# A change to a kernel

A Trainium2 kernel in raw Bass. Each change is traced through the code before it is run; then its result is given, and at the end why.

## The inputs

From the reference program:

~~~python
kernel_name = 'mk_seq_preln_d1_jaxref_r2_746ca2'
~~~

The reference program's inputs, by name, type and shape:

~~~text
L0_attn_x: float32 [8, 1024, 512]
L0_attn_w_qkv: float32 [512, 1536]
L0_attn_wo: float32 [512, 512]
L0_attn_lambda_q1: float32 [32]
L0_attn_lambda_q2: float32 [32]
L0_attn_lambda_k1: float32 [32]
L0_attn_lambda_k2: float32 [32]
L0_attn_norm_w: float32 [16, 32]
L0_ffn_fast_b: float32 [16, 16]
L0_ffn_w_fc: float32 [2048, 512]
L0_ffn_w_proj: float32 [512, 2048]
L0_ffn_u: float32 [2048, 16]
L0_ffn_v: float32 [16, 512]
L0_ffn_gate: float32 []
~~~

## The kernel

This version passes the check below. Parts that the changes do not touch are left out, as marked.

~~~python
import numpy as np
import concourse.bass as bass
from concourse import mybir
from contextlib import ExitStack
F32 = mybir.dt.float32
FR = mybir.dt.float32r
BF16 = mybir.dt.bfloat16
I32 = mybir.dt.int32
ALU = mybir.AluOpType
ACT = mybir.ActivationFunctionType
AX = mybir.AxisListType
B, S, E, H, HD = 8, 1024, 512, 16, 32
HID, RANK = 2048, 16
NP = H // 2
G = 16 * NP
# ... lines 16 to 36 stand in the diff
    return min(12 + P // 4 * 4 + (0, 0, 2, 3)[P % 4], 4 * NC)
def turn_at(P, d):
# ... lines 39 to 48 stand in the diff
    qsc = nc.dram_tensor("q_scratch", [2, 4, 8, 3, 16, S], F32, kind="Internal").ap()
    ksc = nc.dram_tensor("k_scratch", [2, 4, 8, 3, 16, S], F32, kind="Internal").ap()
    vsc = nc.dram_tensor("v_scratch", [2, NP, 128, 8, 64], F32, kind="Internal").ap()
    out_rows = out.rearrange("b s e -> (b s) e")
    with ExitStack() as top:
        ps = top.enter_context(nc.psum_tensor("ps", [128, 8, 512], F32))
        def sem(name):
            return top.enter_context(nc.semaphore(name))
        def sbuf(ctx, name, shape, dt=F32):
            return ctx.enter_context(nc.sbuf_tensor(name, shape, dt))
        ident = sbuf(top, "ident", [128, 128])
        small = sbuf(top, "small", [128, 64])
        ind = sbuf(top, "ind", [128, 8])
# ... lines 62 to 66 left out
        g1 = top.enter_context(ExitStack())
# ... lines 68 to 89 left out
        wqh = sbuf(g1, "wqh", [128, 4, 3 * E], FR)
        wql = sbuf(g1, "wql", [128, 4, 3 * E], FR)
        xth = sbuf(g1, "xth", [128, 2, 4, 512], FR)
        xtl = sbuf(g1, "xtl", [128, 2, 4, 512], FR)
# ... lines 94 to 96 left out
        with ExitStack() as al:
# ... lines 98 to 102 left out
            on1 = sbuf(al, "on1", [128, 128])
# ... lines 104 to 109 left out
            fo = sbuf(al, "fo", [128, 4, E])
        with ExitStack() as al:
            wst = sbuf(al, "wst", [128, 4, 3 * E])
# ... lines 113 to 119 stand in the diff
        woh = sbuf(g1, "woh", [128, 4, E], FR)
        wol = sbuf(g1, "wol", [128, 4, E], FR)
        rl = sbuf(g1, "rl", [128, 2, E])
        ot = sbuf(g1, "ot", [128, E])
        sq = sbuf(g1, "sq", [128, E])
        on = sbuf(g1, "on", [128, E])
        oth = sbuf(g1, "oth", [128, 4, 128], FR)
        otl = sbuf(g1, "otl", [128, 4, 128], FR)
        xr = sbuf(g1, "xr", [128, E])
        ones = sbuf(g1, "ones", [128, 32])
# ... lines 130 to 134 left out
        rs = sbuf(g1, "rs", [128, 16])
        ln_t = sbuf(g1, "ln_t", [128, 24])
        nmx = sbuf(g1, "nmx", [128, 28])
        ms = sbuf(g1, "ms", [128, 3, 16])
# ... lines 139 to 145 stand in the diff
        s_stg = [sem(f"s_stg{k}") for k in range(2)]
        s_vsg = [sem(f"s_vsg{k}") for k in range(2)]
        s_ring = [sem(f"s_ring{k}") for k in range(RING)]
        s_shift = [sem(f"s_shift{k}") for k in range(RING)]
        s_va = [sem(f"s_va{k}") for k in range(RING)]
        s_vb = [sem(f"s_vb{k}") for k in range(RING)]
# ... lines 152 to 155 left out
        s_pool, s_cst, s_wh, s_wl, s_woh, s_wol, s_lame, s_lamv = (
            sem(n) for n in ("s_pool", "s_cst", "s_wh", "s_wl", "s_woh", "s_wol", "s_lame", "s_lamv"))
        s_lnv, s_lna = sem("s_lnv"), sem("s_lna")
        s_xt, s_xth, s_xtl, s_tile, s_qh, s_ql, s_qx, s_v, s_flv, s_flp = (
            sem(n) for n in ("s_xt", "s_xth", "s_xtl", "s_tile", "s_qh", "s_ql", "s_qx", "s_v", "s_flv", "s_flp"))
        s_sc, s_exp, s_add, s_pv, s_gpe, s_gdve = (
            sem(n) for n in ("s_sc", "s_exp", "s_add", "s_pv", "s_gpe", "s_gdve"))
        s_sum, s_rln, s_rex, s_pt, s_ot, s_tr, s_raw, s_osq, s_ssq, s_rmln, s_rmex, s_on, s_oth, s_otl, s_owo, s_x2v = (
            sem(n) for n in ("s_sum", "s_rln", "s_rex", "s_pt", "s_ot", "s_tr", "s_raw", "s_osq", "s_ssq", "s_rmln",
                             "s_rmex", "s_on", "s_oth", "s_otl", "s_owo", "s_x2v"))
# ... lines 166 to 188 left out
        def gpsimd_program(e):
            e.memset(ident[:], 0.0).then_inc(s_pool, 1)
            e.memset(ind[:], 1.0).then_inc(s_pool, 1)
            e.memset(eps5, 1e-5).then_inc(s_pool, 1)
            e.memset(eps6, 1e-6).then_inc(s_pool, 1)
            e.wait_ge(s_pool, 4)
            e.affine_select(out=ident[:], in_=ident[:], compare_op=ALU.not_equal, fill=1.0, base=0,
                            pattern=[[-1, 128]], channel_multiplier=1).then_inc(s_pool, 1)
            e.affine_select(out=ind[:], in_=ind[:], compare_op=ALU.is_ge, fill=0.0, base=0, pattern=[[-16, 8]],
                            channel_multiplier=1).then_inc(s_pool, 1)
# ... lines 199 to 217 stand in the diff
            e.dma_start(xin[:], x_chunk(C)).then_inc(s_x, 16)
        def sync_store_qk(e, b, c, i):
            m, Q = TILES[i], (2 * b + c) * 8 + i
# ... lines 221 to 223 left out
            if c == 0 and b >= 2:
                last = (b - 2) * NP + 2 * (m % 4)
                e.wait_ge(s_ring[last % 2], 64 * (last // 2 + 1))
                e.wait_ge(s_ring[(last + 1) % 2], 64 * ((last + 1) // 2 + 1))
# ... lines 228 to 230 left out
        def sync_store_v(e, b, c, st):
            t, V = 4 * c + st, (2 * b + c) * 4 + st
            e.wait_ge(s_v, V + 1)
            if b >= 2 and t in (0, 4):
                last = (b - 1) * NP - 1
# ... lines 236 to 239 left out
        def sync_store(e, T):
            C, i = divmod(T, 12)
            if i < 8:
                sync_store_qk(e, C // 2, C % 2, i)
            else:
                sync_store_v(e, C // 2, C % 2, i - 8)
# ... lines 246 to 261 left out
        def sync_load_v(e, P, half):
            b, q = divmod(P, NP)
            r, t0 = P % RING, 4 * half
            V = (2 * b + half) * 4 + 3
            e.wait_ge(s_vsg[1], 16 * (V // 2 + 1))
            e.wait_ge(s_vsg[0], 16 * ((V - 1) // 2 + 1))
            if P >= RING:
                e.wait_ge(s_pv, 16 * (P - RING) + 16)
            e.dma_start(vst[:, r, t0:t0 + 4, :], vsc[b % 2, q, :, t0:t0 + 4, :]).then_inc((s_vb if half else s_va)[r], 16)
# ... lines 271 to 288 left out
        def sync_low_rank(e):
# ... lines 290 to 292 left out
            e.wait_ge(s_pool, 9)
# ... lines 294 to 296 left out
            for q4 in range(4):
                e.dma_start(vrep[32 * q4:32 * q4 + 16, :], v).then_inc(s_fb, 16)
        def sync_post(e, X, d):
            if not 0 <= X < NPAIR:
                return
            b, p = divmod(X, NP)
            if d == 13:
# ... lines 304 to 310 stand in the diff
        def sync_posts(e, P, d):
            for a in range(3, 0, -1):
                sync_post(e, P - a, 8 * (a - 1) + d)
        def sync_rows(e, n):
            e.wait_ge(s_x2, 16 * NP * (n // 2 + 1))
            if n >= 2:
                e.wait_ge(s_res, 4 * (n - 1))
            else:
                e.wait_ge(s_pv, NSLOT - 3 + n)
                e.wait_ge(s_add, n_add(NPAIR - 1, 1, 4 + n))
            e.dma_start(x2[:, n % 2, :, :], x2d[n * 512:(n + 1) * 512, :].rearrange("(t p) e -> p t e", p=128)) \
                .then_inc(s_x2l[n % 2], 16)
        def sync_out(e, n, rt):
            e.wait_ge(s_res, 4 * n + rt + 1)
            rows = n * 512 + rt * 128
            e.dma_start(out_rows[rows:rows + 128, :], fo[:, rt, :]).then_inc(s_out[rt], 16)
        def sync_program(e):
# ... lines 328 to 337 left out
            e.dma_start(wos, wo.rearrange("(k p) n -> p k n", p=128)).then_inc(s_wo, 16)
# ... lines 339 to 344 left out
            sync_load_v(e, 0, 0)
            sync_load_v(e, 0, 1)
            sync_shift(e, 0)
# ... lines 348 to 361 stand in the diff
                        sync_weights(e, 0)
                        sync_weights(e, 1)
                    if d == 1 and P == NPAIR - NP + 1:
                        sync_low_rank(e)
# ... lines 366 to 378 stand in the diff
                        sync_out(e, n - 1, rt)
# ... lines 380 to 385 left out
        def pe_turn(e, C, k, bk):
            e.wait_ge(s_lnv, 16 * (C + 1))
            for st in range(4):
                t = e.transpose(ps[:, bk, st * 128:(st + 1) * 128], xin[:, st, k * 128:(k + 1) * 128], ident[:])
            t.then_inc(s_xt, 1)
        def tile_read(e, T):
            C, i = divmod(T, 12)
            if i < 8:
                e.wait_ge(s_ql, 8 * C + i + 1)
            else:
                e.wait_ge(s_v, 4 * C + i - 7)
        def pe_tile(e, T, bk, n0, n1):
            C, i = divmod(T, 12)
            if n0 == 0 and T == 0:
                e.wait_ge(s_wl, 4)
            for n in range(n0, n1):
                k, part = divmod(n, 3)
                if i == 0 and part == 0:
                    e.wait_ge(s_xtl, 4 * C + k + 1)
                w = (wqh, wql, wqh)[part]
                xx = (xth, xth, xtl)[part][:, C % 2]
                if i < 8:
                    m0 = TILES[i] * 128
                    t = e.matmul(ps[:, bk, :], w[:, k, m0:m0 + 128], xx[:, k, :], start=(n == 0), stop=(n == 11))
                else:
                    st = i - 8
                    t = e.matmul(ps[:, bk, :], xx[:, k, st * 128:(st + 1) * 128], w[:, k, 2 * E:3 * E],
# ... lines 413 to 429 stand in the diff
        def pe_shift(e, flag, P):
            r, base_pe, base_dve = P % RING, 33 * P, 34 * P
            with e.If(flag > 0):
                e.wait_ge(s_ring[r], 64 * (P // RING + 1))
                if P:
                    e.wait_ge(s_exp, n_half(16 * (P - 1) + 11, 0))
                else:
                    e.wait_ge(s_v, 8)
                for i in range(32):
                    sl, st = i // 8, i % 8
                    rows = slice(64 * (sl // 2), 64 * (sl // 2) + 48)
# ... lines 441 to 451 left out
        def pe_score(e, P, k, c):
            gg, j, t, r = 16 * P + k, k // 8, k % 8, P % RING
# ... lines 454 to 461 left out
            for hh in range(2):
                rows = slice(64 * hh, 64 * hh + ROWS)
# ... lines 464 to 466 left out
        def pe_pv(e, gg):
            P, k = divmod(gg, 16)
            j, t, r, sl = k // 8, k % 8, P % RING, gg % NPB
            e.wait_ge(s_exp, n_half(gg, 1))
            if k == 0:
                e.wait_ge(s_va[r], 16 * (P // RING + 1))
# ... lines 473 to 528 stand in the diff
                                     stop=(kk == 3 and i == 2))
                if d == 15:
                    t.then_inc(s_owo, 1)
        def pe_posts(e, P, d):
            for a in range(3, 0, -1):
                pe_post(e, P - a, 8 * (a - 1) + d)
        def pe_up(e, n, i):
            bf, uu = n % 2, n * 16 + i
            bk = 4 + uu % 2
# ... lines 538 to 544 stand in the diff
            if i == 0:
# ... lines 546 to 599 left out
        def pe_ternary(e, i, m):
            u4 = 4 * i + m
            e.wait_ge(s_tern, u4 + 1)
            if u4:
                e.wait_ge(s_tt, u4)
            else:
                tile_read(e, 24 * B - 1)
            for k in range(4):
                t = e.transpose(ps[:, 6, k * 128:(k + 1) * 128], tt[:, (4 * m + k) * 128:(4 * m + k + 1) * 128], ident[:])
            t.then_inc(s_ttr, 1)
        def pe_low_rank_factors(e):
            e.wait_ge(s_exp, 2 * NSLOT)
# ... lines 612 to 617 left out
            for k in range(4):
                t = e.transpose(ps[:, 0, k * 128:(k + 1) * 128], vrep[:, k * 128:(k + 1) * 128], ident[:])
            t.then_inc(s_w2p, 1)
# ... lines 621 to 628 stand in the diff
                             stop=True)
            t.then_inc(s_w2p, 1)
        def pe_row_scales(e):
            e.wait_ge(s_pool, 10)
# ... lines 633 to 636 left out
        def tensor_program(e):
            e.wait_ge(s_pool, 7)
            for k in range(4):
                pe_turn(e, 0, k, k)
            for T in range(24):
# ... lines 642 to 647 left out
                if 6 <= i < 10:
                    k = i - 6
                    if C:
                        e.wait_ge(s_xtl, 4 * C + k + 1)
# ... lines 652 to 654 left out
            flag = load_flag(e, 0)
            pe_shift(e, flag, 0)
            pe_score(e, 0, 0, 0)
            for P in range(NPAIR):
# ... lines 659 to 713 stand in the diff
            pe_post(e, NPAIR - 1, 3)
# ... lines 715 to 740 left out
        def act_turn(e, C, k, bk):
            e.wait_ge(s_xt, 4 * C + k + 1)
            if C >= 2 and k == 0:
                e.wait_ge(s_tile, 12 * (C - 1))
            e.activation(xth[:, C % 2, k, :], ps[:, bk, :], ACT.Copy).then_inc(s_xth, 1)
        def act_tile(e, T, bk):
            C, i = divmod(T, 12)
            e.wait_ge(s_tile, T + 1)
            if i < 8:
                Q = C * 8 + i
                if Q < 16:
                    if Q == 0:
                        e.wait_ge(s_wl, 4)
                    if Q >= STG:
                        stored(e, Q - STG)
                        e.wait_ge(s_qx, Q - STG + 1)
                elif Q >= 18:
                    stored(e, Q - 2)
                    e.wait_ge(s_qx, Q - 1)
                e.activation(stage(Q)[:, 0, :], ps[:, bk, :], ACT.Copy).then_inc(s_qh, 1)
            else:
                V = 4 * C + i - 8
                if V >= 2:
                    e.wait_ge(s_vsg[V % 2], 16 * (V // 2))
                e.activation(vsg[:, V % 2, :], ps[:, bk, :], ACT.Copy, scale=TINY).then_inc(s_v, 1)
        def act_exp(e, P, k, c):
            gg = 16 * P + k
            sl = gg % NPB
            e.wait_ge(s_sc, n_half(gg, c))
            if c == 0:
# ... lines 771 to 778 stand in the diff
            e.activation(pr[:, sl, c, :, :], ps[:, 2 * c:2 * c + 2, :], ACT.Exp, scale=SCALE).then_inc(s_exp, 1)
        def act_sum_ln(e, X, j):
# ... lines 781 to 787 stand in the diff
        def act_post(e, X, d, half):
            if not 0 <= X < NPAIR:
                return
# ... lines 791 to 811 stand in the diff
                e.activation(oth[:], on[:].rearrange("p (k n) -> p k n", k=4), ACT.Copy).then_inc(s_oth, 1)
        def act_posts(e, P, d, half):
# ... lines 814 to 822 left out
        def act_ternary(e, i, m):
            u4 = 4 * i + m
            e.wait_ge(s_ttr, u4 + 1)
            if u4 == 0:
                e.wait_ge(s_xtl, 4 * NC)
            if u4 == 16:
                stored(e, 8 * NC - 1)
                stored(e, 8 * NC - 2)
            dst = tT[:, :, u4 * 128:(u4 + 1) * 128] if i < 4 else tP[:, 4 * m:4 * m + 4, (i - 4) * 128:(i - 3) * 128]
            e.activation(dst, ps[:, 6, :].rearrange("p (k n) -> p k n", k=4), ACT.Copy).then_inc(s_tt, 1)
# ... lines 833 to 845 left out
        def scalar_program(e):
# ... lines 847 to 866 left out
            for P in range(NPAIR):
                w, more = P // 4, 3 * P + 24 < 24 * B
                tile = P - (NPAIR - NP)
                for d in range(8):
# ... lines 871 to 877 left out
                    if P % 4 == 0 and d == 6 and w + 3 < NC:
                        act_ln(e, w + 3, mv, ln_t, rs)
# ... lines 880 to 900 stand in the diff
            e.wait_ge(s_ttr, 32)
            vps = ps[:, 0, :].rearrange("p (k n) -> p k n", k=4)
            e.activation(vth[:, :, 0:96], vps[:, :, 0:96], ACT.Copy)
            e.activation(vtl[:, :, 96:128], vps[:, :, 96:128], ACT.Copy).then_inc(s_vta, 1)
# ... lines 905 to 917 stand in the diff
                    e.wait_ge(s_up, uu + 1)
# ... lines 919 to 980 left out
        def dve_turn(e, C, k, bk):
            e.wait_ge(s_xth, 4 * C + k + 1)
            e.tensor_tensor(xtl[:, C % 2, k, :], ps[:, bk, :], xth[:, C % 2, k, :], ALU.subtract).then_inc(s_xtl, 1)
        def dve_low(e, T, bk):
            C, i = divmod(T, 12)
            if i < 8:
                Q = C * 8 + i
                e.wait_ge(s_qh, Q + 1)
                e.tensor_tensor(stage(Q)[:, 1, :], ps[:, bk, :], stage(Q)[:, 0, :], ALU.subtract).then_inc(s_ql, 1)
        def dve_bound(e, T):
            C, i = divmod(T, 12)
            if i < 8:
                Q, col = C * 8 + i, (C % 2) * 8 + TILES[i]
                e.wait_ge(s_qh, Q + 1)
                if C >= 2 and i == 0:
                    e.wait_ge(s_flv, 6 * (C // 2 - 1) + 2)
                e.tensor_reduce(nmx[:, col:col + 1], stage(Q)[:, 0, :], AX.X, ALU.max, apply_absolute_value=True) \
                    .then_inc(s_qx, 1)
        def dve_flag(e, b, n):
            if n == 0:
                e.wait_ge(s_qx, 16 * (b + 1))
                e.tensor_tensor(nmx[:, 16:24], nmx[:, 0:8], nmx[:, 8:16], ALU.max).then_inc(s_flv, 1)
                e.wait_ge(s_flv, 6 * b + 1)
                if b:
                    e.wait_ge(s_flp, 2 * b - 1)
# ... lines 1006 to 1017 stand in the diff
        def dve_shift(e, flag, P):
            base_pe, base_dve = 33 * P, 34 * P
            with e.If(flag > 0):
                e.wait_ge(s_flv, 6 * (P // NP + 1))
# ... lines 1022 to 1028 left out
                e.tensor_scalar(mh[:, 0, :], ps[0:32, 0, 0:128], -1.0, None, ALU.mult).then_inc(s_gdve, 1)
                e.wait_ge(s_gdve, base_dve + 33)
                e.scalar_tensor_tensor(out=mh[:, 1, :], in0=ps[0:32, 0, 0:128], scalar=-1.0, in1=mh[:, 0, :], op0=ALU.mult,
                                       op1=ALU.subtract).then_inc(s_gdve, 1)
            with e.Else():
# ... lines 1034 to 1059 stand in the diff
                    e.wait_ge(s_tr, X)
                e.scalar_tensor_tensor(out=ot[:], in0=ps[:, 5, :], scalar=neglam, in1=rl[:, 1, :], op0=ALU.mult,
# ... lines 1062 to 1083 stand in the diff
                                       op1=ALU.add).then_inc(s_x2v, 1)
        def dve_posts(e, P, d, half):
            for a in range(3, 0, -1):
                dve_post(e, P - a, 8 * (a - 1) + d, half)
        def dve_sum(e, X):
            e.wait_ge(s_rex, 2 * X + 1)
            e.wait_ge(s_pv, 16 * X + 8)
            e.tensor_tensor(rl[:, 0, :], ps[:, 4, :], rl[:, 0, :], ALU.mult).then_inc(s_pt, 1)
        def n_scale(i):
            return 7 * i + max(i - 4, 0)
        def dve_ternary_scale(e, i):
            fc, c = i < 4, n_scale(i)
            sc, c0, n = (scf, 4 * i, 4) if fc else (scp, i - 4, 1)
            cols = slice(c0, c0 + n)
# ... lines 1098 to 1133 left out
        def vector_program(e):
# ... lines 1135 to 1159 left out
            for T in range(24):
# ... lines 1161 to 1171 left out
                if T in (20, 21, 22):
                    dve_flag(e, 0, T - 20)
            e.wait_ge(s_woh, 1)
# ... lines 1175 to 1201 stand in the diff
                        if tile >= 0 and (d, half) in ((5, 1), (6, 0)):
                            for a in range(2):
# ... lines 1204 to 1206 left out
                        dve_add(e, P, 2 * d + half)
                        if q == NP - 1 and P + 1 < NPAIR and (d, half) == (4, 0):
# ... lines 1209 to 1216 stand in the diff
                e.tensor_scalar(fbm[:, t8, :], fba[:], ind[:, t8:t8 + 1], None, ALU.mult)
            e.wait_ge(s_w2p, 1)
            e.wait_ge(s_sum, 2 * NPAIR)
            e.tensor_copy(ut[:].rearrange("p g n -> p (g n)"), ps[:, 1, 0:256]).then_inc(s_w2v, 1)
# ... lines 1221 to 1228 stand in the diff
                            ALU.subtract).then_inc(s_vtv, 2)
# ... lines 1230 to 1236 left out
            dve_low_rank_weights(e, 3)
            for n in range(6, 11):
# ... lines 1239 to 1250 stand in the diff
                    e.wait_ge(s_rb, uu + 1)
                    if uu >= 2:
                        e.wait_ge(s_hh, uu - 1)
                    e.tensor_tensor(sb2[:, uu % 2, :], rb[:, uu % 2, :], rb[:, uu % 2, :], ALU.mult).then_inc(s_sb, 1)
                    e.wait_ge(s_hh, uu + 1)
# ... lines 1256 to 1262 stand in the diff
                    if i in (1, 2) and n:
                        for rt in (2 * i - 2, 2 * i - 1):
# ... lines 1265 to 1280 left out
        def dve_low_rank(e, n):
            e.wait_ge(s_za, 2 * (n + 1))
            e.tensor_tensor(zt[64:96, n % 2, :], ps[64:96, 6, :], zq[64:96, :], ALU.subtract).then_inc(s_zv, 1)
            e.tensor_copy(zt[96:128, n % 2, :], ps[96:128, 6, :]).then_inc(s_zv, 1)
# ... lines 1285 to 1322 left out
~~~

## The check

Each version is built for the chip and then run in the instruction-level simulator with its race detector on. The run must end, and the outputs must be finite and agree with the reference within bounds. A version can fail by a data race, a semaphore race, a deadlock, NaN or inf, wrong values, a read of memory that it has not written, or a refusal by the build. The simulator fills memory that was never written with NaN and refuses most reads of bytes that still belong to an earlier tile. The race detector takes semaphore waits and drains, with what follows from them, as order. Queue order serves between TensorE's matmuls and transposes, except in the row-tile case below; on another engine it does not order a compute instruction's write after an earlier compute instruction's read, whatever the distance. It also counts as data races, when nothing orders them, two engines on one PSUM bank and 32-partition quadrant, reads included; two matmuls from different row tiles of one tiling mode into one bank and quadrant; and two Pool instructions in which different Q7 cores both read or both write the same 16 partitions, the cores being counted from each operand's start partition. A wait on an engine's compute instruction covers its earlier compute instructions. Most reads of SBUF or PSUM bytes last written under another tensor's name are refused, padding included.

## Change 1, to the kernel above

~~~diff
--- before.py
+++ after.py
@@ -16,21 +16,23 @@
 SCALE = float(1.0 / np.sqrt(np.float32(HD)))
 LAMBDA_INIT = 0.8
 SAFE, TINY = 41.0, 2.0 ** -10
-RING, NPB = 2, 4
+RING, NPB = 2, 5
 NPAIR = B * NP
 NSLOT = 16 * NPAIR
 NC = 2 * B
 NB2 = B * S // 512
 TILES = (0, 4, 1, 5, 2, 6, 3, 7)
-PIECES = {0: (0, 0, 6), 1: (0, 6, 12), 2: (1, 0, 8), 3: (1, 8, 12), 4: (2, 0, 6), 5: (2, 6, 12)}
+SLOTS = (8, 4, 6, 6, 8, 4, 6, 6)
+TILE_BANK = (6, 7, 6)
+TERNARY = (0, 2, 3, 4)
 STG = 8
 ROWS = 50
 def n_half(gg, c):
     return 2 * gg + c + 1
 def n_add(P, j, t):
-    return (2 * P + j) * 7 + max(t, 1)
-def sum_bank(P, j):
-    return 3 if 2 * P + j == 2 * NPAIR - 1 else 7
+    return 13 * P + 6 * j + max(t, 1)
+def split_wo(X):
+    return 0 <= X and 3 * (X + 2) + 24 < 24 * B
 def tile_of(m):
     return 2 * m if m < 4 else 2 * (m - 4) + 1
 def turned(P):
@@ -39,10 +41,10 @@
     C, r = P // 4 + 3, P % 4
     if C >= NC or r == 0:
         return None
-    if d == 6:
-        return C, r, 4
-    if d == 2 and r == 1:
-        return C, 0, 5
+    if d == 7:
+        return C, (0, 2, 3)[r - 1]
+    if d == 0 and r == 2:
+        return C, 1
     return None
 def build(nc, x, wqkv, wo, lq1, lq2, lk1, lk2, norm_w, fast_b, w_fc, w_proj, u, v, gate, out):
     x2d = nc.dram_tensor("x2_scratch", [B * S, E], F32, kind="Internal").ap()
@@ -113,7 +115,7 @@
         with ExitStack() as al:
             stp = sbuf(al, "stp", [128, STG, 2, 512], FR)
         pr = sbuf(g1, "pr", [128, NPB, 2, 2, 512])
-        acc = sbuf(g1, "acc", [128, 2, 2 * S])
+        acc = sbuf(g1, "acc", [128, 2 * S])
         qst = sbuf(g1, "qst", [128, RING, 2, S], FR)
         kst = sbuf(g1, "kst", [128, RING, 2, S], FR)
         vst = sbuf(g1, "vst", [128, RING, 8, 64])
@@ -139,7 +141,7 @@
         nfl = sbuf(g1, "nfl", [8, 8])
         fl = sbuf(g1, "fl", [1, 1], I32)
         lam = on[:, 0:4 * HD].rearrange("p (a d) -> p a d", a=4)
-        wos = acc[:, 0, :].rearrange("p (k n) -> p k n", k=4)
+        wos = acc[:].rearrange("p (k n) -> p k n", k=4)
         s_small, s_x, s_wo, s_xr, s_x2 = (sem(n) for n in ("s_small", "s_x", "s_wo", "s_xr", "s_x2"))
         s_w = [sem(f"s_w{k}") for k in range(4)]
         s_stp = [sem(f"s_stp{k}") for k in range(STG)]
@@ -199,19 +201,12 @@
             e.wait_ge(s_pool, 6)
             e.affine_select(out=ind[:], in_=ind[:], compare_op=ALU.is_ge, fill=0.0, base=15, pattern=[[16, 8]],
                             channel_multiplier=-1).then_inc(s_pool, 1)
-            for X in range(NPAIR):
-                if X == NPAIR - NP:
-                    for r in range(2):
-                        e.wait_ge(s_vsg[r], 16 * 2 * NC)
-                    e.memset(fba[:], 0.0).then_inc(s_pool, 1)
-                    e.memset(vrep[:], 0.0).then_inc(s_pool, 1)
-                if X == NPAIR - 1:
-                    e.wait_ge(s_sum, 2 * NPAIR)
-                    e.memset(on1[:], 1.0).then_inc(s_pool, 1)
-                e.wait_ge(s_raw, X + 1)
-                if X:
-                    e.wait_ge(s_ssq, X)
-                e.tensor_tensor(sq[:], on[:], on[:], ALU.mult).then_inc(s_osq, 1)
+            for r in range(2):
+                e.wait_ge(s_vsg[r], 16 * 2 * NC)
+            e.memset(fba[:], 0.0).then_inc(s_pool, 1)
+            e.memset(vrep[:], 0.0).then_inc(s_pool, 1)
+            e.wait_ge(s_sum, 2 * NPAIR)
+            e.memset(on1[:], 1.0).then_inc(s_pool, 1)
         def sync_x(e, C):
             if C:
                 e.wait_ge(s_xt, 4 * C)
@@ -304,7 +299,7 @@
                 if X:
                     e.wait_ge(s_x2, 16 * X)
                 e.dma_start(xr[:], x[b].rearrange("(d g) e -> g d e", g=32)[4 * p:4 * p + 4]).then_inc(s_xr, 16)
-            if d == 16:
+            if d == 18:
                 e.wait_ge(s_x2v, X + 1)
                 rows = x2d[b * S:(b + 1) * S, :].rearrange("(d g) e -> g d e", g=32)[4 * p:4 * p + 4]
                 e.dma_start(rows, xr[:]).then_inc(s_x2, 16)
@@ -348,14 +343,18 @@
             for P in range(NPAIR):
                 w, more = P // 4, 3 * P + 24 < 24 * B
                 for d in range(8):
+                    if d == 0 and P and 3 * P + 21 < 24 * B:
+                        sync_store(e, 3 * P + 23)
+                    if d == 0 and P:
+                        sync_load_v(e, P, 1)
                     if d == 0 and P + 1 < NPAIR:
                         sync_load_qk(e, P + 1)
                     if d == 6 and P + 1 < NPAIR:
                         sync_shift(e, P + 1)
-                    if d in (2, 4, 6) and more:
-                        sync_store(e, 3 * P + 24 + d // 2 - 1)
-                    if d in (2, 7) and P + 1 < NPAIR:
-                        sync_load_v(e, P + 1, d // 7)
+                    if d in (4, 6) and more:
+                        sync_store(e, 3 * P + 22 + d // 2)
+                    if d == 2 and P + 1 < NPAIR:
+                        sync_load_v(e, P + 1, 0)
                     if d == 7 and P % 4 == 3 and w + 4 < NC:
                         sync_x(e, w + 4)
                     if d == 7 and P == NPAIR - NP - 1:
@@ -366,13 +365,13 @@
                     if d == 7 and NPAIR - NP <= P < NPAIR - 2:
                         sync_weights(e, P - (NPAIR - NP) + 2)
                     sync_posts(e, P, d)
-            sync_post(e, NPAIR - 3, 16)
+            sync_post(e, NPAIR - 3, 18)
             sync_rows(e, 0)
             sync_post(e, NPAIR - 2, 13)
             sync_rows(e, 1)
-            sync_post(e, NPAIR - 2, 16)
+            sync_post(e, NPAIR - 2, 18)
             sync_post(e, NPAIR - 1, 13)
-            sync_post(e, NPAIR - 1, 16)
+            sync_post(e, NPAIR - 1, 18)
             for n in range(NB2):
                 if n:
                     for rt in range(4):
@@ -413,17 +412,74 @@
                                  start=(n == 0), stop=(n == 11))
             if n1 == 12:
                 t.then_inc(s_tile, 1)
+        def pe_tile_half(e, T, h, n):
+            C, i = divmod(T, 12)
+            a = T % 3
+            rows = slice(64 * h, 64 * h + 64)
+            k, part = divmod(n, 3)
+            if h == 0 and n == 0:
+                if a == 1 and T > 33:
+                    e.wait_ge(s_x2v, (T - 24) // 3 - 2)
+                elif a == 1:
+                    e.wait_ge(s_xtl, 12)
+                    e.wait_ge(s_flv, 5)
+                elif T > 24:
+                    tile_read(e, T - 2 if a == 2 else T - 1)
+                else:
+                    e.wait_ge(s_xtl, 12)
+            if i == 0 and h == 0 and part == 0:
+                e.wait_ge(s_xtl, 4 * C + k + 1)
+            w = (wqh, wql, wqh)[part]
+            xx = (xth, xth, xtl)[part][:, C % 2]
+            begin, end = h == 0 and n == 0, h == 1 and n == 11
+            if i < 8:
+                m0 = TILES[i] * 128
+                t = e.matmul(ps[:, TILE_BANK[a], :], w[rows, k, m0:m0 + 128], xx[rows, k, :], start=begin, stop=end)
+            else:
+                st = i - 8
+                t = e.matmul(ps[:, TILE_BANK[a], :], xx[rows, k, st * 128:(st + 1) * 128], w[rows, k, 2 * E:3 * E],
+                             start=begin, stop=end)
+            if end:
+                t.then_inc(s_tile, 1)
+        def pe_wo_half(e, X, h, n):
+            rows = slice(64 * h, 64 * h + 64)
+            kk, i = divmod(n, 3)
+            if h == 0 and n == 0:
+                e.wait_ge(s_otl, X + 1)
+                e.wait_ge(s_wol, 1)
+                tile_read(e, 24 + 3 * (X + 2) + 1)
+            o_, w_ = ((oth, woh), (oth, wol), (otl, woh))[i]
+            t = e.matmul(ps[:, 7, :], o_[rows, kk, :], w_[rows, kk, :], start=(h == 0 and n == 0), stop=(h == 1 and n == 11))
+            if h == 1 and n == 11:
+                t.then_inc(s_owo, 1)
+        def pe_halves(e, P, d):
+            n0 = SLOTS[d - 1] if d % 2 else 0
+            T = 24 + 3 * P
+            for n in range(n0, n0 + SLOTS[d]):
+                if T < 24 * B:
+                    if d < 6:
+                        pe_tile_half(e, T + d // 2, 0, n)
+                    elif split_wo(P - 2):
+                        pe_wo_half(e, P - 2, 0, n)
+                    if d >= 2:
+                        pe_tile_half(e, T + d // 2 - 1, 1, n)
+                if d < 2 and split_wo(P - 3):
+                    pe_wo_half(e, P - 3, 1, n)
         def pe_flag(e, b, n):
+            bk = 4 + n if b else 7
             if n == 0:
                 e.wait_ge(s_flv, 6 * b + 2)
                 if b:
-                    e.wait_ge(s_rln, 2 * (b * NP - 1))
+                    e.wait_ge(s_pt, 2 * (b * NP - 2) + 1)
+                    e.wait_ge(s_xtl, turned(b * NP - 1))
                 else:
                     e.wait_ge(s_xtl, 12)
-                e.matmul(ps[0:8, 7, 0:4], ind[:], nmx[:, 24:28], start=True, stop=True).then_inc(s_flp, 1)
+                e.matmul(ps[0:8, bk, 0:4], ind[:], nmx[:, 24:28], start=True, stop=True).then_inc(s_flp, 1)
             else:
                 e.wait_ge(s_flv, 6 * b + 4)
-                e.matmul(ps[0:1, 7, 8:9], nfl[0:8, 4:5], ones[0:8, 0:1], start=True, stop=True).then_inc(s_flp, 1)
+                if b:
+                    e.wait_ge(s_ot, b * NP - 1)
+                e.matmul(ps[0:1, bk, 8:9], nfl[0:8, 4:5], ones[0:8, 0:1], start=True, stop=True).then_inc(s_flp, 1)
         def load_flag(e, b):
             e.wait_ge(s_flv, 6 * b + 5)
             return e.value_load(fl[0:1, 0:1], min_val=0, max_val=8)
@@ -473,56 +529,57 @@
             if k == 4:
                 e.wait_ge(s_vb[r], 16 * (P // RING + 1))
             if t == 0:
-                if P:
-                    e.wait_ge(s_pt, 2 * (P - 1) + j + 1)
+                if gg:
+                    e.wait_ge(s_rln, 2 * P + j)
                 else:
                     e.wait_ge(s_xtl, 12)
-                if j == 0:
-                    e.wait_ge(s_xtl, turned(P))
-                elif P:
-                    e.wait_ge(s_raw, P)
             for hh in range(2):
                 for c in range(2):
                     c4 = 2 * hh + c
                     ins = e.matmul(ps[32 * c4:32 * c4 + 32, 4 + j, :], vst[:, r, t, 32 * hh:32 * hh + 32],
                                    pr[:, sl, c, hh, :], start=(t == 0), stop=(t == 7), skip_group_check=True)
             ins.then_inc(s_pv, 1)
-        def pe_sum(e, X, j):
-            e.wait_ge(s_add, n_add(X, j, 7))
-            bk = sum_bank(X, j)
-            if bk == 3:
-                e.wait_ge(s_exp, 2 * NSLOT)
-            elif j == 0:
-                e.wait_ge(s_rln, 2 * X)
-                e.wait_ge(s_flv, 6 * min((X + 1) // NP + 1, B) - 1)
-            else:
-                e.wait_ge(s_rln, 2 * X + 1)
-                if X >= 2:
-                    e.wait_ge(s_x2v, X - 1)
+        def pe_ones(e, bk, cols, start, stop):
             for hh in range(2):
                 for c in range(2):
-                    c4 = 2 * hh + c
-                    t = e.matmul(ps[32 * c4:32 * c4 + 32, bk, :], ones[:], acc[:, j, (2 * c + hh) * 512:(2 * c + hh + 1) * 512],
-                                 start=True, stop=True, skip_group_check=True)
-            t.then_inc(s_sum, 1)
+                    c4, q0 = 2 * hh + c, (2 * c + hh) * 512
+                    t = e.matmul(ps[32 * c4:32 * c4 + 32, bk, :], ones[:], cols[:, q0:q0 + 512], start=start, stop=stop,
+                                 skip_group_check=True)
+            return t
+        def pe_sum_step(e, P):
+            gg = 16 * P + 7
+            e.wait_ge(s_exp, n_half(gg, 1))
+            if P:
+                e.wait_ge(s_raw, P)
+            else:
+                e.wait_ge(s_xtl, 12)
+            pe_ones(e, 5, pr[:, gg % NPB].rearrange("p c h n -> p (c h n)"), True, False)
+        def pe_sum_0(e, P):
+            e.wait_ge(s_add, n_add(P, 0, 6))
+            pe_ones(e, 5, acc[:], False, True).then_inc(s_sum, 1)
+        def pe_sum_1(e, X):
+            e.wait_ge(s_add, n_add(X, 1, 7))
+            e.wait_ge(s_pt, 2 * X + 1)
+            e.wait_ge(s_xtl, turned(X + 1))
+            if (X + 1) % NP == NP - 1 and X + 2 < NPAIR:
+                e.wait_ge(s_flv, 6 * ((X + 1) // NP + 1) + 3)
+            pe_ones(e, 4, acc[:], True, True).then_inc(s_sum, 1)
         def pe_post(e, X, d):
             if not 0 <= X < NPAIR:
                 return
             if d == 3:
                 e.wait_ge(s_ot, X + 1)
-                e.wait_ge(s_xtl, min(turned(X + 1) + (X % 4 == 0), 4 * NC))
+                if (X + 1) % NP == NP - 1 and X + 2 < NPAIR:
+                    e.wait_ge(s_flv, 6 * ((X + 1) // NP + 1) + 5)
                 for kk in range(4):
                     t = e.transpose(ps[:, 5, kk * 128:(kk + 1) * 128], ot[:, kk * 128:(kk + 1) * 128], ident[:])
                 t.then_inc(s_tr, 1)
-            if d in (14, 15):
+            if d in (14, 15) and not split_wo(X):
                 if d == 14:
                     e.wait_ge(s_otl, X + 1)
-                    e.wait_ge(s_rln, 2 * X + 5 if X < NPAIR - 2 else 2 * NPAIR - (X == NPAIR - 2))
-                    e.wait_ge(s_wol, 1)
+                    e.wait_ge(s_x2v, X)
                     if X == NPAIR - 1:
                         e.wait_ge(s_yl, 4)
-                    if X:
-                        e.wait_ge(s_x2v, X)
                 for kk in range(2 * d - 28, 2 * d - 26):
                     for i, (o_, w_) in enumerate(((oth, woh), (oth, wol), (otl, woh))):
                         t = e.matmul(ps[:, 7, :], o_[:, kk, :], w_[:, kk, :], start=(kk == 0 and i == 0),
@@ -538,7 +595,7 @@
             if uu >= 2:
                 e.wait_ge(s_rb, uu - 1)
             elif uu == 0:
-                e.wait_ge(s_pt, 2 * NPAIR - 1)
+                e.wait_ge(s_rln, 2 * NPAIR)
                 e.wait_ge(s_w2v, 6)
             else:
                 e.wait_ge(s_raw, NPAIR)
@@ -621,8 +678,6 @@
         def pe_low_rank_weights(e, n):
             bk = 2 + n % 2
             e.wait_ge(s_w2v, 2 if n < 2 else n + 1)
-            if n == 1:
-                e.wait_ge(s_rln, 2 * NPAIR)
             for t4 in range(4):
                 i = 4 * n + t4
                 t = e.matmul(ps[:, bk, t4 * 128:(t4 + 1) * 128], fbm[:, i % 8, :], ut[:, i // 8, :], start=True,
@@ -659,55 +714,51 @@
                 q = P % NP
                 for d in range(8):
                     k, gg = 2 * d, 16 * P + 2 * d
+                    last = 3 * P + 24 >= 24 * B
+                    if d == 1 and P:
+                        pe_sum_1(e, P - 1)
+                    if d == 5:
+                        pe_sum_0(e, P)
                     if gg >= 4:
+                        pe_pv(e, gg - 4)
+                    if gg >= 4 and not last:
                         pe_pv(e, gg - 3)
-                    if d == 1 and P:
-                        pe_sum(e, P - 1, 1)
-                    if d == 5:
-                        pe_sum(e, P, 0)
-                    last = 3 * P + 24 >= 24 * B
-                    if gg >= 2 and not last:
-                        pe_pv(e, gg - 2)
+                    if d == 4:
+                        pe_sum_step(e, P)
+                    if q == NP - 1 and P + 1 < NPAIR and d == 0:
+                        pe_flag(e, P // NP + 1, 0)
+                    if turn_at(P, d):
+                        if d:
+                            e.wait_ge(s_pt, 2 * P + 1)
+                        else:
+                            e.wait_ge(s_xtl, turned(P) - 1)
+                        pe_turn(e, *turn_at(P, d), 4)
+                    if not last:
+                        pe_posts(e, P, d)
                     pe_score(e, P, k, 1)
                     pe_score(e, P, k + 1, 0)
+                    pe_halves(e, P, d)
                     if last:
-                        pe_pv(e, gg - 2)
-                    if d in PIECES and 3 * P + 24 < 24 * B:
-                        a, n0, n1 = PIECES[d]
-                        T = 24 + 3 * P + a
-                        if n0 == 0:
-                            if T > 24:
-                                tile_read(e, T - 1)
-                            else:
-                                e.wait_ge(s_xtl, 12)
-                        pe_tile(e, T, 6, n0, n1)
-                    if q == NP - 1 and P + 1 < NPAIR:
-                        if d in (2, 3):
-                            pe_flag(e, P // NP + 1, d - 2)
-                        if d == 4:
-                            flag = load_flag(e, P // NP + 1)
-                    if turn_at(P, d):
-                        e.wait_ge(s_pt, 2 * P + (1 if d == 6 else 0))
-                        pe_turn(e, *turn_at(P, d))
-                    pe_posts(e, P, d)
-                    if last and d >= 6:
-                        pe_ternary(e, P - (NPAIR - NP), d - 6)
-                    if last and d < 2 and P > NPAIR - NP:
-                        pe_ternary(e, P - (NPAIR - NP) - 1, d + 2)
+                        pe_pv(e, gg - 3)
+                        pe_posts(e, P, d)
+                    if P > NPAIR - NP and d in TERNARY:
+                        pe_ternary(e, P - (NPAIR - NP) - 1, TERNARY.index(d))
+                    if q == NP - 1 and P + 1 < NPAIR and d == 4:
+                        flag = load_flag(e, P // NP + 1)
                     if d == 5 and P + 1 < NPAIR:
                         pe_shift(e, flag, P + 1)
                     pe_score(e, P, k + 1, 1)
                     if gg + 2 < NSLOT:
                         pe_score(e, (gg + 2) // 16, (gg + 2) % 16, 0)
-            pe_pv(e, NSLOT - 3)
-            pe_pv(e, NSLOT - 2)
-            pe_ternary(e, 7, 2)
-            pe_pv(e, NSLOT - 1)
-            pe_ternary(e, 7, 3)
+                    if q == NP - 1 and P + 1 < NPAIR and d == 2:
+                        pe_flag(e, P // NP + 1, 1)
+            for m in range(4):
+                pe_pv(e, NSLOT - 4 + m)
+                pe_ternary(e, 7, m)
             pe_post(e, NPAIR - 2, 14)
             pe_post(e, NPAIR - 2, 15)
             pe_low_rank_factors(e)
-            pe_sum(e, NPAIR - 1, 1)
+            pe_sum_1(e, NPAIR - 1)
             pe_low_rank_weights(e, 0)
             pe_low_rank_weights(e, 1)
             pe_row_scales(e)
@@ -771,8 +822,11 @@
                 if gg >= NPB:
                     f = gg - NPB
                     e.wait_ge(s_pv, f + 1)
-                    e.wait_ge(s_add, n_add(f // 16, (f // 8) % 2, f % 8))
-                else:
+                    if f % 16 == 7:
+                        e.wait_ge(s_sum, 2 * (f // 16) + 1)
+                    else:
+                        e.wait_ge(s_add, n_add(f // 16, (f // 8) % 2, f % 8))
+                elif gg < 4:
                     for Q in range(2 * gg, 2 * gg + 2):
                         stored(e, 8 + Q)
                         e.wait_ge(s_qx, 8 + Q + 1)
@@ -781,7 +835,7 @@
             e.wait_ge(s_sum, 2 * X + j + 1)
             if X:
                 e.wait_ge(s_ot, X)
-            e.activation(rl[:, j, :], ps[:, sum_bank(X, j), :], ACT.Ln, scale=TINY).then_inc(s_rln, 1)
+            e.activation(rl[:, j, :], ps[:, 5 - j, :], ACT.Ln, scale=TINY).then_inc(s_rln, 1)
         def act_sum_exp(e, X, j):
             e.wait_ge(s_rln, 2 * X + j + 1)
             e.activation(rl[:, j, :], rl[:, j, :], ACT.Exp, scale=-1.0).then_inc(s_rex, 1)
@@ -791,21 +845,26 @@
             if d == 1 and half == 0:
                 act_sum_ln(e, X, 1)
                 act_sum_exp(e, X, 1)
-            if d == 4 and half == 0:
+            if d == 3 and half == 1:
                 e.wait_ge(s_tr, X + 1)
                 if X:
                     e.wait_ge(s_otl, X)
                 else:
                     e.wait_ge(s_lamv, 7)
                 e.activation(on[:], ps[:, 5, :], ACT.Copy).then_inc(s_raw, 1)
-            if d == 6 and half == 1:
+            if d == 4 and half == 0:
+                e.wait_ge(s_raw, X + 1)
+                if X:
+                    e.wait_ge(s_ssq, X)
+                e.activation(sq[:], on[:], ACT.Square).then_inc(s_osq, 1)
+            if d == 6 and half == 0:
                 e.wait_ge(s_ssq, X + 1)
                 e.activation(ms[:, 1, :], ms[:, 0, :], ACT.Ln, bias=eps6, scale=1.0 / HD).then_inc(s_rmln, 1)
                 e.wait_ge(s_rmln, X + 1)
                 if X:
                     e.wait_ge(s_on, X)
                 e.activation(ms[:, 2, :], ms[:, 1, :], ACT.Exp, scale=-0.5).then_inc(s_rmex, 1)
-            if d == 8 and half == 1:
+            if d == 7 and half == 0:
                 e.wait_ge(s_on, X + 1)
                 if X:
                     e.wait_ge(s_owo, X)
@@ -880,21 +939,18 @@
                     act_posts(e, P, d, 0)
                     act_exp(e, P, k, 1)
                     act_exp(e, P, k + 1, 0)
-                    if d in (1, 3, 5) and more:
-                        act_tile(e, 24 + 3 * P + d // 2, 6)
+                    if d in (3, 5, 7) and more:
+                        act_tile(e, 24 + 3 * P + d // 2 - 1, TILE_BANK[d // 2 - 1])
                     if turn_at(P, d):
-                        act_turn(e, *turn_at(P, d))
+                        act_turn(e, *turn_at(P, d), 4)
                     if d in (2, 3) and tile >= 0:
                         act_magnitudes(e, tile, 2 * d - 3)
                     act_posts(e, P, d, 1)
-                    if d >= 6 and tile >= 0:
-                        act_ternary(e, tile, d - 6)
-                    if d < 2 and tile >= 1:
-                        act_ternary(e, tile - 1, d + 2)
                     act_exp(e, P, k + 1, 1)
-            act_post(e, NPAIR - 2, 8, 1)
-            act_ternary(e, 7, 2)
-            act_ternary(e, 7, 3)
+                    if tile >= 1 and d in TERNARY:
+                        act_ternary(e, tile - 1, TERNARY.index(d))
+            for m in range(4):
+                act_ternary(e, 7, m)
             act_post(e, NPAIR - 1, 1, 0)
             e.wait_ge(s_w2p, 2)
             e.wait_ge(s_tern, 32)
@@ -905,13 +961,14 @@
             for n in range(4):
                 e.wait_ge(s_w2p, (3, 4, 6, 7)[n])
                 e.activation(w2s[:, n * 512:(n + 1) * 512], ps[:, 2 + n % 2, :], ACT.Copy).then_inc(s_w2a, 1)
+            act_post(e, NPAIR - 1, 3, 1)
             act_post(e, NPAIR - 1, 4, 0)
             act_ln(e, 2 * B, mv2, ln2, rs2)
             for k in range(4):
                 act_turn_rows(e, 0, k)
-            act_post(e, NPAIR - 1, 6, 1)
+            act_post(e, NPAIR - 1, 6, 0)
             act_low_rank(e, 0)
-            act_post(e, NPAIR - 1, 8, 1)
+            act_post(e, NPAIR - 1, 7, 0)
             for n in range(NB2):
                 for i in range(16):
                     uu = n * 16 + i
@@ -1006,12 +1063,12 @@
                 e.tensor_tensor(nmx[:, 24:28], nmx[:, 16:20], nmx[:, 20:24], ALU.mult).then_inc(s_flv, 1)
             if n == 1:
                 e.wait_ge(s_flp, 2 * b + 1)
-                e.tensor_scalar(nfl[:, 0:4], ps[0:8, 7, 0:4], SAFE / SCALE, None, ALU.is_gt).then_inc(s_flv, 1)
+                e.tensor_scalar(nfl[:, 0:4], ps[0:8, 4 if b else 7, 0:4], SAFE / SCALE, None, ALU.is_gt).then_inc(s_flv, 1)
                 e.wait_ge(s_flv, 6 * b + 3)
                 e.tensor_reduce(nfl[:, 4:5], nfl[:, 0:4], AX.X, ALU.max).then_inc(s_flv, 1)
             if n == 2:
                 e.wait_ge(s_flp, 2 * b + 2)
-                e.tensor_copy(fl[:], ps[0:1, 7, 8:9]).then_inc(s_flv, 1)
+                e.tensor_copy(fl[:], ps[0:1, 5 if b else 7, 8:9]).then_inc(s_flv, 1)
                 if b:
                     e.wait_ge(s_shift[1], 64 * (b * NP // 2))
                 e.memset(mh[:].bitcast(F32), 0.0).then_inc(s_flv, 1)
@@ -1034,26 +1091,25 @@
                 e.sem_inc(s_gdve, 34)
         def dve_add(e, P, k):
             gg, j, t = 16 * P + k, k // 8, k % 8
-            if t == 0:
+            if t == 0 or k == 7:
                 return
-            sl = gg % NPB
             e.wait_ge(s_exp, n_half(gg, 1))
-            new = pr[:, sl].rearrange("p c h n -> p (c h n)")
+            new = pr[:, gg % NPB].rearrange("p c h n -> p (c h n)")
             if t == 1:
-                if P:
-                    e.wait_ge(s_sum, 2 * (P - 1) + j + 1)
+                if 2 * P + j:
+                    e.wait_ge(s_sum, 2 * P + j)
                 else:
                     e.wait_ge(s_wol, 1)
                 old = pr[:, (gg - 1) % NPB].rearrange("p c h n -> p (c h n)")
             else:
                 e.wait_ge(s_add, n_add(P, j, t - 1))
-                old = acc[:, j, :]
-            e.tensor_tensor(acc[:, j, :], old, new, ALU.add).then_inc(s_add, 1)
+                old = acc[:]
+            e.tensor_tensor(acc[:], old, new, ALU.add).then_inc(s_add, 1)
         def dve_post(e, X, d, half):
             if not 0 <= X < NPAIR:
                 return
             p = X % NP
-            if d == 1 and half == 0:
+            if d == 1 and half == 1:
                 e.wait_ge(s_rex, 2 * X + 2)
                 e.wait_ge(s_pv, 16 * X + 16)
                 if X:
@@ -1062,22 +1118,22 @@
                                        op1=ALU.mult).then_inc(s_pt, 1)
                 e.wait_ge(s_pt, 2 * X + 2)
                 e.tensor_tensor(ot[:], ot[:], rl[:, 0, :], ALU.add).then_inc(s_ot, 1)
-            if d == 5 and half == 1:
+            if d == 4 and half == 1:
                 e.wait_ge(s_osq, X + 1)
                 if X:
                     e.wait_ge(s_rmln, X)
                 e.tensor_reduce(ms[:, 0, :], sq[:].rearrange("p (g d) -> p g d", d=HD), AX.X, ALU.add) \
                     .then_inc(s_ssq, 1)
-            if d == 7 and half == 1:
+            if d == 6 and half == 1:
                 e.wait_ge(s_rmex, X + 1)
                 heads = on[:].rearrange("p (g d) -> p g d", d=HD)
                 e.tensor_tensor(heads, heads, ms[:, 2, :].unsqueeze(2).broadcast_to([128, 16, HD]), ALU.mult) \
                     .then_inc(s_on, 1)
-            if d == 9 and half == 1:
+            if d == 7 and half == 1:
                 e.wait_ge(s_oth, X + 1)
                 e.tensor_tensor(otl[:], on[:].rearrange("p (k n) -> p k n", k=4), oth[:], ALU.subtract) \
                     .then_inc(s_otl, 1)
-            if d == 16 and half == 0:
+            if d == 17 and half == 1:
                 e.wait_ge(s_owo, X + 1)
                 e.wait_ge(s_xr, 16 * (X + 1))
                 e.scalar_tensor_tensor(out=xr[:], in0=ps[:, 7, :], scalar=nw[:, p:p + 1], in1=xr[:], op0=ALU.mult,
@@ -1175,27 +1231,28 @@
             e.tensor_tensor(wol[:], wos, woh[:], ALU.subtract).then_inc(s_wol, 1)
             flag = load_flag(e, 0)
             dve_shift(e, flag, 0)
-            steps = {(1, 1): (0,), (2, 0): (1,), (3, 0): (2,), (4, 0): (3,), (5, 0): (4,), (6, 1): (6,), (7, 0): (7,),
-                     (7, 1): (8,)}
-            rest = {(0, 0): (9,), (0, 1): (10,)}
+            steps = {(2, 0): (0,), (2, 1): (1,), (3, 0): (2,), (4, 0): (3,), (5, 0): (4,), (6, 1): (6,), (7, 0): (7,)}
+            rest = {(0, 1): (8,), (1, 0): (9,), (2, 0): (10,)}
             for P in range(NPAIR):
                 w, q, more = P // 4, P % NP, 3 * P + 24 < 24 * B
                 for d in range(8):
                     for half in range(2):
                         if half == 1 and turn_at(P, d):
-                            dve_turn(e, *turn_at(P, d))
-                        if d == 5 and half == 0:
+                            dve_turn(e, *turn_at(P, d), 4)
+                        if d == 5 and half == 1:
                             dve_sum(e, P)
                         dve_posts(e, P, d, half)
-                        if d in (1, 3, 5) and half == 1 and more:
-                            dve_low(e, 24 + 3 * P + d // 2, 6)
-                        if (d, half) in ((2, 1), (4, 0), (6, 0)) and more:
-                            dve_bound(e, 24 + 3 * P + d // 2 - 1)
+                        if d in (3, 5, 7) and half == 1 and more:
+                            dve_low(e, 24 + 3 * P + d // 2 - 1, TILE_BANK[d // 2 - 1])
+                        if (d, half) in ((4, 1), (6, 1)) and more:
+                            dve_bound(e, 24 + 3 * P + d // 2 - 2)
+                        if (d, half) == (0, 1) and P and 3 * P + 21 < 24 * B:
+                            dve_bound(e, 24 + 3 * P - 1)
                         if P % 4 < 2 and w + 3 < NC:
                             for n in (rest if P % 4 else steps).get((d, half), ()):
                                 dve_ln_step(e, w + 3, n)
-                        if q == NP - 1 and P + 1 < NPAIR and (d, half) in ((1, 1), (2, 1), (3, 1)):
-                            dve_flag(e, P // NP + 1, d - 1)
+                        if q == NP - 1 and P + 1 < NPAIR and (d, half) in ((0, 0), (0, 1), (3, 0)):
+                            dve_flag(e, P // NP + 1, half if d == 0 else 2)
                         tile = P - (NPAIR - NP)
                         if tile >= 0 and (d, half) == (4, 0):
                             dve_ternary_scale(e, tile)
@@ -1209,8 +1266,7 @@
                             flag = load_flag(e, P // NP + 1)
                         if P + 1 < NPAIR and (d, half) == (5, 0):
                             dve_shift(e, flag, P + 1)
-            dve_post(e, NPAIR - 3, 16, 0)
-            dve_post(e, NPAIR - 2, 9, 1)
+            dve_post(e, NPAIR - 3, 17, 1)
             e.wait_ge(s_fb, 16 * 12)
             e.wait_ge(s_pv, NSLOT)
             for t8 in range(8):
@@ -1221,8 +1277,8 @@
             for n in range(4):
                 ins = e.tensor_scalar(dg[:, n, :], ident[:], scp[:, 0, n:n + 1], None, ALU.mult)
             ins.then_inc(s_prow, 1)
-            dve_post(e, NPAIR - 1, 1, 0)
-            dve_post(e, NPAIR - 2, 16, 0)
+            dve_post(e, NPAIR - 1, 1, 1)
+            dve_post(e, NPAIR - 2, 17, 1)
             e.wait_ge(s_vta, 1)
             low = slice(96, 128)
             e.tensor_tensor(vth[:, :, low], ps[:, 0, :].rearrange("p (k n) -> p k n", k=4)[:, :, low], vtl[:, :, low],
@@ -1239,12 +1295,12 @@
                 dve_ln_step(e, 2 * B, n)
             dve_turn_rows(e, 0, 0)
             dve_turn_rows(e, 0, 1)
-            dve_post(e, NPAIR - 1, 5, 1)
+            dve_post(e, NPAIR - 1, 4, 1)
             dve_turn_rows(e, 0, 2)
             dve_turn_rows(e, 0, 3)
+            dve_post(e, NPAIR - 1, 6, 1)
+            dve_low_rank(e, 0)
             dve_post(e, NPAIR - 1, 7, 1)
-            dve_low_rank(e, 0)
-            dve_post(e, NPAIR - 1, 9, 1)
             for n in range(NB2):
                 for i in range(16):
                     uu = n * 16 + i
@@ -1256,7 +1312,7 @@
                     e.tensor_tensor(hl_[:, uu % 3, :], sb2[:, uu % 2, :], hh_[:, uu % 3, :], ALU.subtract) \
                         .then_inc(s_hl, 1)
                     if n == 0 and i == 2:
-                        dve_post(e, NPAIR - 1, 16, 0)
+                        dve_post(e, NPAIR - 1, 17, 1)
                     if i == 0 and n:
                         for rt in range(4):
                             dve_finish(e, n - 1, rt)
~~~

### Trace

1. Hunks in diff order:
 - Constants: `NPB` 4→5, `SLOTS`, `TILE_BANK`, `TERNARY`; `n_add` becomes 13 adds per pair; `split_wo` is new.
 - `turn_at`: turns at d=7 and d=0, bank 4.
 - `acc` becomes one buffer; `wos` views it.
 - Pool: per-pair square removed; memsets kept.
 - Sync: x2 store at d=18; store and V-load slots moved.
 - PE: K=64 halves of tiles (banks 6, 7, 6) and of wo (bank 7); flags on banks 4/5; `pe_sum_step`/`pe_sum_0` on bank 5, `pe_sum_1` on bank 4.
 - ACT: exp waits, `rl` source bank `5 - j`, raw at 3.5, square, norm, `oth` at d=7.
 - DVE: one `acc`, post slots 1.5, 4.5, 6.5, 7.5, 17.5, moved flags and bounds.
 - Epilogues follow these moves.

2. `n_add`. `dve_add` returns for t==0 and k==7, so j=0 gives adds t=1..6 (6) and j=1 gives t=1..7 (7), 13 per pair. `13 * P + 6 * j + max(t, 1)`: P=0,j=0,t=6 → 6; j=1,t=1 → 7; j=1,t=7 → 13; P=1,t=1 → 14. The counts agree.

3. `pr` with five slots. Does exp gg=12 overwrite slot 7 too early? f=7 gives `s_sum` ≥ 1, the increment of `pe_sum_0`, which follows `pe_sum_step` on PE. The slot's pv is covered by `s_pv` ≥ 8. For f=8, n_add(0,1,0)=7 is the add t=1 that reads slot 8. Ordered.

4. Single `acc`. k=9 of P writes it after `s_sum` ≥ 2P+1 (sum 0 has read it); k=1 of P+1 after `s_sum` ≥ 2(P+1). DVE meets the latter at (0,1), while `pe_sum_1` sits at PE d=1. That sum needs `turned(P)` and, on flag pairs, s_flv +3; both `dve_turn` at (0,1) and `dve_flag` at (0,1) come before `dve_add` in that half. No cycle there.

5. Bank 4. pv j=0, then `dve_sum` (s_pt ≥ 2P+1), then the turn at d=7, the turn at d=0 of r=2 (`turned(P) - 1`), the flag, `pe_sum_1` (s_pt, turned, flv), then pv t=0 of the next pair after `s_rln` ≥ 2P. Each writer waits for the last reader.

6. Bank 5. The transpose at d=3 waits s_ot, and flv +5 on flag pairs; `pe_sum_step` waits `s_raw` ≥ P; `pe_sum_0` accumulates with no start; pv k=8 waits `s_rln` ≥ 2P+1. The flag n=1 waits s_ot ≥ b*NP-1. These close.

7. Banks 6 and 7. T=25 waits flv 5. T=28 and 31 carry no direct reader wait; T=27 already waited `tile_read(26)`, whose DVE low follows that of 25. T=30 waited for tile 29, after 28. T=34 waits s_x2v ≥ 1. Tile a=2 waits T-2, a=0 waits T-1, and wo waits tile a=1 of its pair.

8. Row tiles: half 0 of tile 24 ends in bank 6 at d=1 and half 1 begins there at d=2. Queue order does not serve across row tiles of one tiling mode in one bank and quadrant. The score waits between them are left out, so this point stays undecided and the verdict does not rest on it.

9. Slot ranges: d=0 covers n=0..7, d=1 covers n=8..11; d=2 covers 0..5, d=3 covers 6..11. Twelve matmuls per half are complete.

10. When does wo of pair X finish? `pe_halves` runs `pe_wo_half(e, P - 2, 0, n)` at d=6,7 and `pe_wo_half(e, P - 3, 1, n)` at d<2. For X=0: half 0 at P=2, d=6,7; half 1 at P=3, d=0 (n=0..7) and d=1 (n=8..11). `s_owo` is incremented only at h==1, n==11, that is at P=3, d=1. `split_wo(0)`: 30 < 192 is true, so `pe_post` issues no other wo for X=0.

11. Who waits for that count? ACT writes `oth` for X=1 in the block now at `if d == 7 and half == 0`, under `if X: e.wait_ge(s_owo, X)`: s_owo ≥ 1. It was d=8 half 1 before, after both wo pieces at d=14,15 of the previous pair. The body of `act_posts` is left out, so DVE is followed through printed lines.

12. DVE: `dve_posts` calls `dve_post(e, P - a, 8 * (a - 1) + d, half)`. With P=2, d=7, half=1, a=1: X=1, d=7. It waits `s_oth` ≥ 2. The second s_oth increment is ACT's write for X=1, which needs s_owo ≥ 1. DVE therefore stands at P=2, (7,1), before `dve_add(e, 2, 15)`, which comes later in that half.

13. Can PE reach wo(0) half 1, n=11 meanwhile? At P=3, d=1 the first call is `pe_sum_1(e, 2)`, with `e.wait_ge(s_add, n_add(2, 1, 7))` = 26+6+7 = 39. The 39th add is k=15 of P=2, the one DVE has not issued. `pe_halves(e, 3, 1)` stands behind this wait on PE. The cycle is: PE `pe_sum_1(2)` → DVE add 39 → DVE `s_oth` ≥ 2 → ACT `s_owo` ≥ 1 → PE wo(0), behind `pe_sum_1(2)`. No increment comes from elsewhere: `s_owo` has no other source before X=54.

14. A second cycle should appear if ACT's posts follow the same pair mapping. `act_posts(e, P, d, 0)` precedes `act_exp(e, P, k, 1)`, so exp(2,14,1) would be stuck, while PE at P=3, d=1 runs `pe_pv(46)`, which waits for that exp. It points the same way.

15. Remaining places. Xr: the load for X at pair X+2, d=5 follows the store of X-1 at pair X+2, d=2. This closes. X=1 at P=2 is the first trip with `if X` true, so the stall comes early. X=0 skips that wait, so P=1 passes it.

16. Weighing: the cycle of step 13 involves only waits and program order and holds on every schedule. The row-tile question of step 8 rests on unseen waits and ranks below it. The forecast is that PE, ACT and DVE stop around the end of pair 2 and the start of pair 3, with no further progress.

Verdict before the run: it deadlocks (chance of passing: 3 in 100).

### Result

The version deadlocked.

~~~text
DeadlockException: Deadlock detected!
simulate(): machine quiescent with 11 timeline(s) still parked — deadlock:
  Core 0: ACT waits for PE, PE waits for ACT.
  The program has branches, so an instruction said to be still to come may never run.
  Core 0: ACT is stuck at I-32819 (Activation, kernel.py:871): s_owo (Sem179) is 0 and must be >= 1. PE I-1791 (Matmult, kernel.py:452) would add 1, but comes 61 instructions after I-1715, where PE is stuck; 63 more instructions would add to it.
  Core 0: PE is stuck at I-1715 (Matmult, kernel.py:520): s_exp (Sem160) is 93 and must be >= 94. ACT I-32821 (Activation, kernel.py:833) would add 1, but comes 1 instruction after I-32819, where ACT is stuck; 1954 more instructions would add to it.
  Core 0: DVE is stuck at I-43629 (EventSemaphore, just before kernel.py:1107): s_exp (Sem160) is 93 and must be >= 94. ACT I-32821 (Activation, kernel.py:833) would add 1, but comes 1 instruction after I-32819, where ACT is stuck; 1954 more instructions would add to it.
  Core 0: PL is stuck at I-55233 (EventSemaphore, just before kernel.py:206): s_vsg0 (Sem119) is 64 and must be >= 512. SP I-55487 (DMACopy, kernel.py:233) would add 16, but SP is stuck at it; 27
~~~

## Trying a fix

Steps 10 to 14 found it: ACT waits for s_owo >= 1 before its last s_exp increment, which PE and DVE await at 94; PE's wo lies 61 instructions further on. oth must follow that wo, otl precede the next raw copy: post slot 10 meets both.

~~~diff
--- before.py
+++ after.py
@@ -865,5 +865,5 @@
                     e.wait_ge(s_on, X)
                 e.activation(ms[:, 2, :], ms[:, 1, :], ACT.Exp, scale=-0.5).then_inc(s_rmex, 1)
-            if d == 7 and half == 0:
+            if d == 10 and half == 0:
                 e.wait_ge(s_on, X + 1)
                 if X:
@@ -950,4 +950,5 @@
                     if tile >= 1 and d in TERNARY:
                         act_ternary(e, tile - 1, TERNARY.index(d))
+            act_post(e, NPAIR - 2, 10, 0)
             for m in range(4):
                 act_ternary(e, 7, m)
@@ -969,5 +970,5 @@
             act_post(e, NPAIR - 1, 6, 0)
             act_low_rank(e, 0)
-            act_post(e, NPAIR - 1, 7, 0)
+            act_post(e, NPAIR - 1, 10, 0)
             for n in range(NB2):
                 for i in range(16):
@@ -1130,5 +1131,5 @@
                 e.tensor_tensor(heads, heads, ms[:, 2, :].unsqueeze(2).broadcast_to([128, 16, HD]), ALU.mult) \
                     .then_inc(s_on, 1)
-            if d == 7 and half == 1:
+            if d == 10 and half == 1:
                 e.wait_ge(s_oth, X + 1)
                 e.tensor_tensor(otl[:], on[:].rearrange("p (k n) -> p k n", k=4), oth[:], ALU.subtract) \
@@ -1268,4 +1269,5 @@
                             dve_shift(e, flag, P + 1)
             dve_post(e, NPAIR - 3, 17, 1)
+            dve_post(e, NPAIR - 2, 10, 1)
             e.wait_ge(s_fb, 16 * 12)
             e.wait_ge(s_pv, NSLOT)
@@ -1301,5 +1303,5 @@
             dve_post(e, NPAIR - 1, 6, 1)
             dve_low_rank(e, 0)
-            dve_post(e, NPAIR - 1, 7, 1)
+            dve_post(e, NPAIR - 1, 10, 1)
             for n in range(NB2):
                 for i in range(16):
~~~

The oth copy for X now stands at pair X+2, d=2, after wo of X-1 at d=1. otl follows in the same d, before the raw copy at d=3 and wo at d=6. Both epilogues regain the call for NPAIR-2. No count changes. The remaining risk is a bank or row-tile fault, or a wait in a left-out line, that the early stop hid. Chance of passing: 72 in 100.

The patched version passed the check.

The run confirms that moving `oth` and `otl` to post slot 10, with the new tail calls, cures the deadlock; the patched version was not run on a chip. No hunk was tested alone. Given up is the change's `d == 7` slot for both; they now stand even later than the old 8.5 and 9.5. In the cause, "before its last s_exp increment" is false: it is the 94th, and the message counts 1954 more after it. For ACT, "at pair X+2, d=2" takes `act_posts`, whose body is left out, to map slots to pairs as `dve_posts` does.

## Why change 1 failed

Rule, from code and message: a wait cannot be met by an increment queued behind work that needs the waiter's later instructions. Before the change the unsplit wo of X-1 ended at pair X+1, d=7, ahead of the `oth` post at pair X+2, (0,1). The Trainium skill's page on debugging hangs names unsatisfiable semaphore waits as a cause, so a chip would hang too (not run).

The trace in hindsight. The forecast of a deadlock was right, and steps 10 and 11 decided it. Step 12, "DVE therefore stands at P=2, (7,1)": it stops earlier, at (7,0), on the exp half that add 38, `dve_add(e, 2, 14)`, needs. Steps 13 and 14 place PE at pair 3, d=1 ("PE at P=3, d=1 runs `pe_pv(46)`"). It does not reach `pe_sum_1(2)` or `pe_pv(46)`: by the diff's line numbers, line 520 lies in `pe_score`, most likely in `pe_score(e, 2, 15, 1)` at the end of pair 2, whose wait lines are left out. The order of step 13 is a real latent cycle, not the one met first. Step 14 rightly has exp(2,14,1) blocked but rested on the left-out `act_posts`. The row-tile doubt of step 8 is met in the simulator by the pass of the patched version, which keeps those halves.

To carry over. When a producer is split or moved later in a software pipeline, or its consumer is moved earlier, turn both stage offsets into absolute (pair, step) positions. Then check that nothing the producer's engine needs first lies behind the consumer's wait.
